# Hot-table id path: ids stay int32 from load to mask compare, with a three-slot ring, new semaphores and a new place for the loads in the sync queue

A Trainium2 kernel in raw Bass, reviewed for correctness before it was run.

## The reference

~~~python
import numpy as np
import jax
import jax.numpy as jnp
def _softmax(x, axis=-1):
    return jax.nn.softmax(x, axis=axis)
def _gelu(x):
    return jax.nn.gelu(x, approximate=True)
def _silu(x):
    return jax.nn.silu(x)
def _sigmoid(x):
    return jax.nn.sigmoid(x)
def _layernorm(x, axis=-1, eps=1e-05):
    m = jnp.mean(x, axis=axis, keepdims=True)
    v = jnp.var(x, axis=axis, keepdims=True)
    return (x - m) / jnp.sqrt(v + eps)
def _scatter_add(tgt, idx, src, axis=0):
    return tgt.at[idx].add(src)
def _segment_sum(src, seg, n):
    return jax.ops.segment_sum(src, seg, n)
kernel_name = 'mk_dlrm_tower_d1_rec_r8_0af57e'
def setup_inputs(seed: int=0):
    np.random.seed(seed)
    _w = jnp.asarray
    def _rec_inputs():
        import jax
        import jax.numpy as jnp
        _tk = jax.random.key(seed)
        ids = jnp.stack([jax.random.randint(jax.random.fold_in(_tk, 200 + f), (2048,), 0, v, jnp.int32) for f, v in enumerate([1000, 12500, 1250, 125000, 1000, 12500, 1250, 1250, 1000, 12500, 12500, 12500, 1000, 1250, 1000, 1000, 12500, 12500, 1250, 12500, 1250, 1250, 1250, 1000, 1250, 1250, 1000])], axis=1)
        tbl_0 = 0.05 * jax.random.normal(jax.random.fold_in(_tk, 500 + 0), (1000, 128), jnp.float32)
        tbl_1 = 0.05 * jax.random.normal(jax.random.fold_in(_tk, 500 + 1), (12500, 128), jnp.float32)
        tbl_2 = 0.05 * jax.random.normal(jax.random.fold_in(_tk, 500 + 2), (1250, 128), jnp.float32)
        tbl_3 = 0.05 * jax.random.normal(jax.random.fold_in(_tk, 500 + 3), (125000, 128), jnp.float32)
        tbl_4 = 0.05 * jax.random.normal(jax.random.fold_in(_tk, 500 + 4), (1000, 128), jnp.float32)
        tbl_5 = 0.05 * jax.random.normal(jax.random.fold_in(_tk, 500 + 5), (12500, 128), jnp.float32)
        tbl_6 = 0.05 * jax.random.normal(jax.random.fold_in(_tk, 500 + 6), (1250, 128), jnp.float32)
        tbl_7 = 0.05 * jax.random.normal(jax.random.fold_in(_tk, 500 + 7), (1250, 128), jnp.float32)
        tbl_8 = 0.05 * jax.random.normal(jax.random.fold_in(_tk, 500 + 8), (1000, 128), jnp.float32)
        tbl_9 = 0.05 * jax.random.normal(jax.random.fold_in(_tk, 500 + 9), (12500, 128), jnp.float32)
        tbl_10 = 0.05 * jax.random.normal(jax.random.fold_in(_tk, 500 + 10), (12500, 128), jnp.float32)
        tbl_11 = 0.05 * jax.random.normal(jax.random.fold_in(_tk, 500 + 11), (12500, 128), jnp.float32)
        tbl_12 = 0.05 * jax.random.normal(jax.random.fold_in(_tk, 500 + 12), (1000, 128), jnp.float32)
        tbl_13 = 0.05 * jax.random.normal(jax.random.fold_in(_tk, 500 + 13), (1250, 128), jnp.float32)
        tbl_14 = 0.05 * jax.random.normal(jax.random.fold_in(_tk, 500 + 14), (1000, 128), jnp.float32)
        tbl_15 = 0.05 * jax.random.normal(jax.random.fold_in(_tk, 500 + 15), (1000, 128), jnp.float32)
        tbl_16 = 0.05 * jax.random.normal(jax.random.fold_in(_tk, 500 + 16), (12500, 128), jnp.float32)
        tbl_17 = 0.05 * jax.random.normal(jax.random.fold_in(_tk, 500 + 17), (12500, 128), jnp.float32)
        tbl_18 = 0.05 * jax.random.normal(jax.random.fold_in(_tk, 500 + 18), (1250, 128), jnp.float32)
        tbl_19 = 0.05 * jax.random.normal(jax.random.fold_in(_tk, 500 + 19), (12500, 128), jnp.float32)
        tbl_20 = 0.05 * jax.random.normal(jax.random.fold_in(_tk, 500 + 20), (1250, 128), jnp.float32)
        tbl_21 = 0.05 * jax.random.normal(jax.random.fold_in(_tk, 500 + 21), (1250, 128), jnp.float32)
        tbl_22 = 0.05 * jax.random.normal(jax.random.fold_in(_tk, 500 + 22), (1250, 128), jnp.float32)
        tbl_23 = 0.05 * jax.random.normal(jax.random.fold_in(_tk, 500 + 23), (1000, 128), jnp.float32)
        tbl_24 = 0.05 * jax.random.normal(jax.random.fold_in(_tk, 500 + 24), (1250, 128), jnp.float32)
        tbl_25 = 0.05 * jax.random.normal(jax.random.fold_in(_tk, 500 + 25), (1250, 128), jnp.float32)
        tbl_26 = 0.05 * jax.random.normal(jax.random.fold_in(_tk, 500 + 26), (1000, 128), jnp.float32)
        _rk = jax.random.fold_in(_tk, 7)
        r_bottom_mlp_out = 4.13588e-05 + 0.999923 * jax.random.normal(jax.random.fold_in(_rk, 101), (2048, 128), jnp.float32)
        W_top1 = 0.0405887 * jax.random.normal(jax.random.fold_in(_tk, 801), (607, 512), jnp.float32)
        W_top2 = 0.0441942 * jax.random.normal(jax.random.fold_in(_tk, 802), (512, 256), jnp.float32)
        W_top3 = 0.0625 * jax.random.normal(jax.random.fold_in(_tk, 803), (256, 1), jnp.float32)
        b_top1 = jnp.zeros((512,), jnp.float32)
        b_top2 = jnp.zeros((256,), jnp.float32)
        return (r_bottom_mlp_out, ids, tbl_0, tbl_1, tbl_2, tbl_3, tbl_4, tbl_5, tbl_6, tbl_7, tbl_8, tbl_9, tbl_10, tbl_11, tbl_12, tbl_13, tbl_14, tbl_15, tbl_16, tbl_17, tbl_18, tbl_19, tbl_20, tbl_21, tbl_22, tbl_23, tbl_24, tbl_25, tbl_26, W_top1, b_top1, W_top2, b_top2, W_top3)
    r_bottom_mlp_out, ids, tbl_0, tbl_1, tbl_2, tbl_3, tbl_4, tbl_5, tbl_6, tbl_7, tbl_8, tbl_9, tbl_10, tbl_11, tbl_12, tbl_13, tbl_14, tbl_15, tbl_16, tbl_17, tbl_18, tbl_19, tbl_20, tbl_21, tbl_22, tbl_23, tbl_24, tbl_25, tbl_26, W_top1, b_top1, W_top2, b_top2, W_top3 = _rec_inputs()
    def _L0_rec_setup():
        import jax, jax.numpy as jnp
        import numpy as np
        NUM_FEATURES = 27
        def _tril_indices(F):
            idx = []
            for i in range(F):
                for j in range(i):
                    idx.append(i * F + j)
            return np.asarray(idx, dtype=np.int32)
        TRIL_IDX = _tril_indices(NUM_FEATURES)
        key = jax.random.key(seed)
        k1, k2 = jax.random.split(key)
        B, F, D = (8192, NUM_FEATURES, 128)
        features = jax.random.normal(k1, (B, F, D), dtype=jnp.float32)
        bottom_mlp_out = jax.random.normal(k2, (B, D), dtype=jnp.float32)
        return {'features': features, 'bottom_mlp_out': bottom_mlp_out}
    _L0_rec_all = _L0_rec_setup()
    _L0_rec_in = {k: v for k, v in _L0_rec_all.items() if k in ()}
    del _L0_rec_all
    return {'r_bottom_mlp_out': r_bottom_mlp_out, 'ids': ids, 'tbl_0': tbl_0, 'tbl_1': tbl_1, 'tbl_2': tbl_2, 'tbl_3': tbl_3, 'tbl_4': tbl_4, 'tbl_5': tbl_5, 'tbl_6': tbl_6, 'tbl_7': tbl_7, 'tbl_8': tbl_8, 'tbl_9': tbl_9, 'tbl_10': tbl_10, 'tbl_11': tbl_11, 'tbl_12': tbl_12, 'tbl_13': tbl_13, 'tbl_14': tbl_14, 'tbl_15': tbl_15, 'tbl_16': tbl_16, 'tbl_17': tbl_17, 'tbl_18': tbl_18, 'tbl_19': tbl_19, 'tbl_20': tbl_20, 'tbl_21': tbl_21, 'tbl_22': tbl_22, 'tbl_23': tbl_23, 'tbl_24': tbl_24, 'tbl_25': tbl_25, 'tbl_26': tbl_26, 'W_top1': W_top1, 'b_top1': b_top1, 'W_top2': W_top2, 'b_top2': b_top2, 'W_top3': W_top3}
def reference(r_bottom_mlp_out, ids, tbl_0, tbl_1, tbl_2, tbl_3, tbl_4, tbl_5, tbl_6, tbl_7, tbl_8, tbl_9, tbl_10, tbl_11, tbl_12, tbl_13, tbl_14, tbl_15, tbl_16, tbl_17, tbl_18, tbl_19, tbl_20, tbl_21, tbl_22, tbl_23, tbl_24, tbl_25, tbl_26, W_top1, b_top1, W_top2, b_top2, W_top3):
    import jax
    import jax.numpy as jnp
    def _L0_rec_ref(features, bottom_mlp_out):
        import jax, jax.numpy as jnp
        import numpy as np
        NUM_FEATURES = 27
        def _tril_indices(F):
            idx = []
            for i in range(F):
                for j in range(i):
                    idx.append(i * F + j)
            return np.asarray(idx, dtype=np.int32)
        TRIL_IDX = _tril_indices(NUM_FEATURES)
        B = features.shape[0]
        F = features.shape[1]
        interactions = jnp.einsum('bfd,bgd->bfg', features, features)
        interactions = interactions.reshape(B, F * F)
        x = interactions[:, TRIL_IDX]
        return jnp.concatenate([bottom_mlp_out, x], axis=1)
    e = jnp.stack([tbl_0[ids[:, 0]], tbl_1[ids[:, 1]], tbl_2[ids[:, 2]], tbl_3[ids[:, 3]], tbl_4[ids[:, 4]], tbl_5[ids[:, 5]], tbl_6[ids[:, 6]], tbl_7[ids[:, 7]], tbl_8[ids[:, 8]], tbl_9[ids[:, 9]], tbl_10[ids[:, 10]], tbl_11[ids[:, 11]], tbl_12[ids[:, 12]], tbl_13[ids[:, 13]], tbl_14[ids[:, 14]], tbl_15[ids[:, 15]], tbl_16[ids[:, 16]], tbl_17[ids[:, 17]], tbl_18[ids[:, 18]], tbl_19[ids[:, 19]], tbl_20[ids[:, 20]], tbl_21[ids[:, 21]], tbl_22[ids[:, 22]], tbl_23[ids[:, 23]], tbl_24[ids[:, 24]], tbl_25[ids[:, 25]], tbl_26[ids[:, 26]]], axis=1)
    z = _L0_rec_ref(e, r_bottom_mlp_out)
    z = z.reshape(z.shape[0], -1)
    h = jnp.concatenate([z, r_bottom_mlp_out], axis=1)
    h = jnp.maximum(h @ W_top1 + b_top1, 0.0)
    h = jnp.maximum(h @ W_top2 + b_top2, 0.0)
    y = h @ W_top3
    return y
_drawn_inputs = setup_inputs
def setup_inputs(seed=0):
    import zlib
    import numpy as np
    out = dict(_drawn_inputs(seed))
    spreads = {'b_top1': (0.0, 0.1), 'b_top2': (0.0, 0.1)}
    factors = {'tbl_0': 4.814,
     'tbl_1': 5.115,
     'tbl_2': 4.435,
     'tbl_3': 4.078,
     'tbl_4': 4.742,
     'tbl_5': 4.479,
     'tbl_6': 4.946,
     'tbl_7': 4.196,
     'tbl_8': 4.596,
     'tbl_9': 4.935,
     'tbl_10': 4.397,
     'tbl_11': 4.657,
     'tbl_12': 4.541,
     'tbl_13': 4.353,
     'tbl_14': 4.649,
     'tbl_15': 4.95,
     'tbl_16': 4.77,
     'tbl_17': 4.954,
     'tbl_18': 4.184,
     'tbl_19': 4.291,
     'tbl_20': 4.373,
     'tbl_21': 4.833,
     'tbl_22': 4.613,
     'tbl_23': 4.921,
     'tbl_24': 4.393,
     'tbl_25': 4.892,
     'tbl_26': 4.622}
    for name, (base, spread) in spreads.items():
        noise = np.random.default_rng([zlib.crc32(name.encode()), seed]).standard_normal(out[name].shape)
        drawn = base * np.exp(spread * noise) if base else spread * noise
        out[name] = jnp.asarray(drawn.astype(out[name].dtype))
    for name, factor in factors.items():
        out[name] = (out[name] * factor).astype(out[name].dtype)
    return out
~~~

## The kernel before

This version passed the check below.

~~~python
import concourse.bass as bass
from concourse import mybir
from contextlib import ExitStack
B = 2048
F = 27
D = 128
VOCAB = [1000, 12500, 1250, 125000, 1000, 12500, 1250, 1250, 1000, 12500, 12500, 12500, 1000, 1250,
         1000, 1000, 12500, 12500, 1250, 12500, 1250, 1250, 1250, 1000, 1250, 1250, 1000]
N1, N2 = 512, 256
PAIRS = F * (F - 1) // 2
ROWS = 125
SMALLEST = [f for f in range(F) if VOCAB[f] == 8 * ROWS]
NEXT = [f for f in range(F) if VOCAB[f] == 10 * ROWS]
HOT_TABLES = SMALLEST[:2] + NEXT[:1] + SMALLEST[2:]
HOT = len(HOT_TABLES)
GATHERED_TABLES = [f for f in range(F) if f not in HOT_TABLES]
GATHERED = len(GATHERED_TABLES)
ORDER = HOT_TABLES + GATHERED_TABLES
CHUNKS = [VOCAB[f] // ROWS for f in HOT_TABLES]
HALF = 128
HALVES = B // HALF
TILE = 2 * HALF
WINDOW = 4
WIDE = WINDOW * HALF
OWN = [[0, 1, 2], [3, 4], [5, 6], [7, 8]]
PARTS = 2
PIECE = 2
PIECES = [n // PIECE for n in CHUNKS]
MASKS = 8
SLOTS = 3
STAGES = 3
PAD = 32
PACK = 2
GRAM_ROWS = (PACK - 1) * PAD + F - 1
COLUMNS = 64
STRIPS = 128 // COLUMNS
STRIP = 16
SET = STRIPS * STRIP
SETS = HALF // SET
X_CHUNKS = 3
WEIGHT_LOADS = 6 + X_CHUNKS
SPLIT = 112
def spread(count, most):
    n = -(-count // most)
    sizes = [count // n + (i < count % n) for i in range(n)]
    return [(sum(sizes[:i]), size) for i, size in enumerate(sizes)]
GROUPS = spread(GATHERED, 4)
NG = len(GROUPS)
RING = 2 * NG
BLOCKS = [(F - X_CHUNKS - 3 * r, F - 1 - 3 * r) for r in range(-(-(F - 1) // X_CHUNKS))]
BLOCK_ROW = [sum(n for _, n in BLOCKS[:r]) for r in range(len(BLOCKS))]
X_ROWS = [sum(n for i, n in BLOCKS if i + c > 0) for c in range(X_CHUNKS)]
assert max(X_ROWS) <= 128
LAST = HALVES - 1
TILES = HALVES // 2
UNITS = TILES + 1
BANKS = 3
def used(n, b):
    return (n - b + BANKS - 1) // BANKS
LOOKUPS = [(k, 0, m + 1) for m in range(WINDOW) for k in OWN[m]]
FRONT = len(LOOKUPS)
AFTER = []
for h in range(LAST):
    AFTER.append([len(LOOKUPS) + i for i in range(len(OWN[h % WINDOW]))])
    LOOKUPS += [(k, h + 1, min(WINDOW, LAST - h)) for k in OWN[h % WINDOW]]
PIECES_OF = [PIECES[k] for k, _, _ in LOOKUPS]
EARLY = FRONT - NG
CASTS = [list(range(FRONT + 3, AFTER[1][1] + 1))]
for h in range(1, LAST):
    late = AFTER[h][2:] + (AFTER[h + 1][:2] if h + 1 < LAST else [])
    CASTS.append(late)
def pieces_to(n):
    return sum(PIECES_OF[:n])
def owner(piece):
    return max(n for n in range(len(LOOKUPS)) if pieces_to(n) <= piece)
FRONT_ORDER = [("lookup", n) for n in range(EARLY)]
for g in range(NG):
    FRONT_ORDER += [("transpose", 0, g), ("lookup", EARLY + g)]
FILLS = list(FRONT_ORDER)
for h in range(HALVES):
    if h > 0:
        FILLS += [("transpose", h, g) for g in range(NG)]
    if h < LAST:
        FILLS += [("lookup", n) for n in AFTER[h]]
NUMBER = {what: n for n, what in enumerate(FILLS)}
def transpose_fill(h, g):
    return NUMBER["transpose", h, g]
def lookup_fill(n):
    return NUMBER["lookup", n]
def on_scalar(fill):
    return fill < len(FRONT_ORDER) or fill % 2 == 1
def unit_columns(u):
    if u < TILES - 1:
        return u % 2, 0, TILE
    return (TILES - 1) % 2, (u - TILES + 1) * HALF, HALF
def build(nc, tables, idx_d, hot_ids_d, bottom_d, w1_d, wa_d, wb_d, b1_d, w2_d, b2_d, w3_d, ident_d, rowid_d, out_d):
    fp32, fp16, i32 = mybir.dt.float32, mybir.dt.float16, mybir.dt.int32
    f32r = mybir.dt.float32r
    ALU = mybir.AluOpType
    ACT = mybir.ActivationFunctionType
    ctx = ExitStack()
    with ctx:
        def sb(name, shape, dt):
            return ctx.enter_context(nc.sbuf_tensor(name, shape, dt))
        def ps(name, shape):
            return ctx.enter_context(nc.psum_tensor(name, shape, fp32))
        def sem(name):
            return ctx.enter_context(nc.semaphore(name))
        idx = sb("idx", [128, HALVES, GATHERED], i32)
        rows = sb("rows", [128, 2, GATHERED * D], fp32)
        eT = sb("eT", [128, HALF, PAD], fp32)
        eH = sb("eH", [128, HOT, WIDE], fp32)
        pairs = sb("pairs", [128, (F - 1) * HALF], fp32)
        x = sb("x", [128, 2, 2, X_CHUNKS * HALF], fp32)
        bottom = sb("bottom", [128, 2, TILE], fp32)
        parts = [sb(f"parts{k}", [128, PARTS, CHUNKS[k] * D], f32r) for k in range(HOT)]
        mask = sb("mask", [128, MASKS, PIECE, WIDE], f32r)
        hot_i = sb("hot_i", [128, 2, WIDE], i32)
        hot_f = sb("hot_f", [128, SLOTS, WIDE], fp16)
        rowid = sb("rowid", [128, 8 + 10], fp32)
        ident = sb("ident", [128, 128], fp32)
        w1 = sb("w1", [128, X_CHUNKS + 1, N1], fp32)
        w2 = sb("w2", [128, N1 // 128, N2], fp32)
        w3 = sb("w3", [128, N2 // 128], fp32)
        b1 = sb("b1", [128, N1 // 128], fp32)
        b2 = sb("b2", [128, N2 // 128], fp32)
        h1 = sb("h1", [128, N1 // 128, TILE], fp32)
        wb = h1[:, 0:N1 // TILE, :].rearrange("p m s -> p (m s)")
        h2 = sb("h2", [128, N2 // 128, TILE], fp32)
        y = sb("y", [1, TILE], fp32)
        col_bank = [ps(f"col_bank{b}", [128, 512]) for b in range(BANKS)]
        gram_bank = [ps(f"gram_bank{b}", [128, STRIP // PACK, 32 * PACK]) for b in range(BANKS)]
        mlp_bank = [ps(f"mlp_bank{b}", [128, 2, TILE]) for b in range(2)]
        idx_loaded = sem("idx_loaded")
        gathered = [sem(f"gathered{s}") for s in range(RING)]
        rowid_loaded = sem("rowid_loaded")
        ident_loaded = sem("ident_loaded")
        weights_loaded = sem("weights_loaded")
        w1_summed = sem("w1_summed")
        pads_cleared = sem("pads_cleared")
        table_loaded = [sem(f"table_loaded{s}") for s in range(STAGES)]
        high_made = sem("high_made")
        low_made = sem("low_made")
        hot_ids_loaded = [sem(f"hot_ids_loaded{s}") for s in range(2)]
        hot_ids_cast = sem("hot_ids_cast")
        masks_made = sem("masks_made")
        masks_used = sem("masks_used")
        col_full = [sem(f"col_full{b}") for b in range(BANKS)]
        col_copied = [sem(f"col_copied{b}") for b in range(BANKS)]
        hot_copied = sem("hot_copied")
        gram_full = [sem(f"gram_full{b}") for b in range(BANKS)]
        gram_copied = [sem(f"gram_copied{b}") for b in range(BANKS)]
        x_loaded = [sem(f"x_loaded{p}") for p in range(2)]
        bottom_loaded = [sem(f"bottom_loaded{p}") for p in range(2)]
        l1_full = sem("l1_full")
        h1_made = sem("h1_made")
        l2_full = sem("l2_full")
        h2_made = sem("h2_made")
        l3_full = sem("l3_full")
        y_made = sem("y_made")
        y_stored = sem("y_stored")
        def rows_of(h, g):
            first, size = GROUPS[g]
            return rows[:, h % 2, first * D:(first + size) * D]
        def stage_of(k):
            at = k % STAGES * 8 * D
            return pairs[:, at:at + CHUNKS[k] * D]
        def row_of(k, c):
            at = c if CHUNKS[k] == 8 else 8 + c
            return rowid[0:ROWS, at:at + 1]
        def gathered_count(h, g):
            n = h * NG + g
            return 16 * sum(GROUPS[k % NG][1] for k in range(n % RING, n + 1, RING))
        def transposed(h, g):
            n = transpose_fill(h, g)
            return eT[:, :, HOT + GROUPS[g][0]:HOT + GROUPS[g][0] + GROUPS[g][1]], \
                col_bank[n % BANKS][:, 0:GROUPS[g][1] * HALF].rearrange("p (f s) -> p s f", s=HALF)
        def looked_up(n):
            k, _, wide = LOOKUPS[n]
            first = (WINDOW - wide) * HALF if n < FRONT else 0
            return eH[:, k, first:first + wide * HALF], col_bank[lookup_fill(n) % BANKS][:, 0:wide * HALF]
        def pairs_of(s, t, j):
            a = s * SET + t * STRIP
            return pairs[0:F - 1, :].rearrange("p (g s) -> p g s", s=HALF)[:, :, a + j:a + STRIP:PACK]
        def gram_of(b, t, j):
            row = COLUMNS * t + PAD * j
            return gram_bank[b][row:row + F - 1, :, j * (F - 1):(j + 1) * (F - 1)].rearrange("p q g -> p g q")
        def x_block(h, r):
            (i, n), row = BLOCKS[r], BLOCK_ROW[r]
            c = max(0, 1 - i)
            return x[row:row + n, h // 2 % 2, h % 2, c * HALF:X_CHUNKS * HALF], \
                pairs[0:n, (i + c - 1) * HALF:(i + X_CHUNKS - 1) * HALF]
        def layer1_out(u, m):
            if u == TILES:
                return col_bank[m // 2][:, m % 2 * HALF:(m % 2 + 1) * HALF]
            _, at, size = unit_columns(u)
            return mlp_bank[m // 2][:, m % 2, at:at + size]
        def layer2_out(u, m):
            if u == TILES:
                return col_bank[2][:, m * HALF:(m + 1) * HALF]
            _, at, size = unit_columns(u)
            return mlp_bank[0][:, m, at:at + size]
        def layer3_out(u):
            if u == TILES:
                return gram_bank[0][0:1, :, :].rearrange("p q g -> p (q g)")[:, 0:HALF]
            _, _, size = unit_columns(u)
            return mlp_bank[1][0:1, 0, 0:size]
        block = ctx.enter_context(nc.Block())
        @block.gpsimd
        def _(pool):
            pool.wait_ge(idx_loaded, 16)
            for h in range(HALVES):
                for g, (first, size) in enumerate(GROUPS):
                    before = h * NG + g - RING
                    if before >= 0:
                        n = transpose_fill(before // NG, before % NG)
                        pool.wait_ge(col_full[n % BANKS], n // BANKS + 1)
                    for i in range(size):
                        f = first + i
                        pool.indirect_dma_start(
                            out=rows_of(h, g)[:, i * D:(i + 1) * D], out_offset=None, in_=tables[GATHERED_TABLES[f]],
                            in_offset=bass.IndirectOffsetOnAxis(ap=idx[:, h, f:f + 1], axis=0),
                        ).then_inc(gathered[(h * NG + g) % RING], 16)
        @block.sync
        def _(sp):
            def load_table(k):
                src = tables[HOT_TABLES[k]].rearrange("(p c) d -> p (c d)", c=CHUNKS[k])
                for a, b in ((0, SPLIT), (SPLIT, ROWS)):
                    sp.dma_start(stage_of(k)[a:b, :], src[a:b, :]).then_inc(table_loaded[k % STAGES], 16)
            def load_hot_ids(n):
                _, _, wide = LOOKUPS[n]
                if n >= 2:
                    sp.wait_ge(hot_ids_cast, n - 1)
                src = hot_ids_d[n:n + 1, 0:wide * HALF]
                sp.dma_start(hot_i[:, n % 2, 0:wide * HALF], src.broadcast_to([128, wide * HALF]))\
                    .then_inc(hot_ids_loaded[n % 2], 16)
            def load_bottom(t):
                if t >= 2:
                    sp.wait_ge(l1_full, 2 * (t - 1))
                sp.dma_start(bottom[:, t % 2, :], bottom_d[:, t * TILE:(t + 1) * TILE]).then_inc(bottom_loaded[t % 2], 16)
            def load_x(h, blocks):
                for b in range(BANKS):
                    sp.wait_ge(gram_copied[b], STRIPS * used((h + 1) * SETS, b))
                for r in blocks:
                    out, src = x_block(h, r)
                    sp.dma_start(out, src).then_inc(x_loaded[h % 2], 16)
            def store_y(t):
                sp.wait_ge(y_made, UNITS if t == TILES - 1 else t + 1)
                sp.dma_start(out_d[:, t * TILE:(t + 1) * TILE], y[:, :]).then_inc(y_stored, 16)
            sp.dma_start(idx[:, :, :].rearrange("p h f -> p (h f)"), idx_d).then_inc(idx_loaded, 16)
            load_table(0)
            load_hot_ids(0)
            sp.dma_start(rowid[:, :], rowid_d).then_inc(rowid_loaded, 16)
            load_table(1)
            load_hot_ids(1)
            load_table(2)
            sp.dma_start(ident[:, :], ident_d).then_inc(ident_loaded, 16)
            for k in range(STAGES, HOT):
                load_hot_ids(k - 1)
                sp.wait_ge(low_made, k - STAGES + 1)
                load_table(k)
            load_hot_ids(HOT - 1)
            load_hot_ids(FRONT)
            sp.dma_start(w1[:, X_CHUNKS, :], wa_d).then_inc(weights_loaded, 16)
            sp.dma_start(wb, wb_d).then_inc(weights_loaded, 16)
            for c in range(X_CHUNKS):
                sp.dma_start(w1[0:X_ROWS[c], c, :], w1_d[0:X_ROWS[c], c * N1:(c + 1) * N1]).then_inc(weights_loaded, 16)
            sp.dma_start(w2[:, :, :], w2_d.rearrange("(c p) n -> p c n", p=128)).then_inc(weights_loaded, 16)
            sp.dma_start(w3[:, :], w3_d).then_inc(weights_loaded, 16)
            sp.dma_start(b1[:, :], b1_d).then_inc(weights_loaded, 16)
            sp.dma_start(b2[:, :], b2_d).then_inc(weights_loaded, 16)
            for n in range(FRONT + 1, FRONT + 5):
                load_hot_ids(n)
            for h in range(HALVES):
                for n in CASTS[h] if h < LAST else ():
                    if n + 2 < len(LOOKUPS):
                        load_hot_ids(n + 2)
                if h % 2 == 0:
                    load_bottom(h // 2)
                    if h >= 4:
                        store_y(h // 2 - 2)
                if h == LAST:
                    store_y(TILES - 2)
                load_x(h, range(0, len(BLOCKS), 2) if h == LAST else range(len(BLOCKS)))
            store_y(TILES - 1)
            sp.wait_ge(y_stored, 16 * TILES)
        @block.scalar
        def _(act):
            def cast_ids(n):
                _, _, wide = LOOKUPS[n]
                act.wait_ge(hot_ids_loaded[n % 2], 16 * (n // 2) + 16)
                if n >= SLOTS:
                    act.wait_ge(masks_made, pieces_to(n - SLOTS + 1))
                nc.scalar.activation(hot_f[:, n % SLOTS, 0:wide * HALF], hot_i[:, n % 2, 0:wide * HALF], ACT.Copy)\
                    .then_inc(hot_ids_cast, 1)
            def make_high(k):
                act.wait_ge(table_loaded[k % STAGES], 32 * (k // STAGES) + 32)
                nc.scalar.activation(parts[k][0:ROWS, 0, :], stage_of(k)[0:ROWS, :], ACT.Copy).then_inc(high_made, 1)
            def copy_lookup(n):
                fill = lookup_fill(n)
                if on_scalar(fill):
                    act.wait_ge(col_full[fill % BANKS], fill // BANKS + 1)
                    out, src = looked_up(n)
                    nc.scalar.activation(out, src, ACT.Copy).then_inc(col_copied[fill % BANKS], 1)
            def copy_transposed(h, g):
                fill = transpose_fill(h, g)
                if on_scalar(fill):
                    act.wait_ge(col_full[fill % BANKS], fill // BANKS + 1)
                    out, src = transposed(h, g)
                    nc.scalar.activation(out, src, ACT.Copy).then_inc(col_copied[fill % BANKS], 1)
            def place_hot(h, m):
                at, first, last = (h - m - 1) % WINDOW * HALF, OWN[m][0], OWN[m][-1] + 1
                return nc.scalar.activation(eT[:, :, first:last].rearrange("p s f -> p f s"),
                                            eH[:, first:last, at:at + HALF], ACT.Copy)
            def place_early(h):
                for b in range(BANKS):
                    act.wait_ge(gram_full[b], used(h * SETS, b))
                for m in range(WINDOW):
                    if m != (h - 1) % WINDOW:
                        place_hot(h, m)
            def place_late(h):
                for n in AFTER[h - 1]:
                    fill = lookup_fill(n)
                    act.wait_ge(col_copied[fill % BANKS], fill // BANKS + 1)
                place_hot(h, (h - 1) % WINDOW).then_inc(hot_copied, 1)
            def copy_pairs(h):
                if h > 0:
                    act.wait_ge(x_loaded[(h - 1) % 2], 16 * len(BLOCKS) * ((h - 1) // 2 + 1))
                else:
                    act.wait_ge(low_made, HOT)
                for s in range(SETS):
                    n = h * SETS + s
                    act.wait_ge(gram_full[n % BANKS], n // BANKS + 1)
                    for j in range(PACK):
                        last = nc.scalar.activation(pairs_of(s, 1, j), gram_of(n % BANKS, 1, j), ACT.Copy)
                    last.then_inc(gram_copied[n % BANKS], 1)
            def relu1(u, b):
                _, at, size = unit_columns(u)
                act.wait_ge(l1_full, 2 * u + b + 1)
                if u == 0 and b == 0:
                    act.wait_ge(w1_summed, 1)
                for m in range(2 * b, 2 * b + 2):
                    last = nc.scalar.activation(h1[:, m, at:at + size], layer1_out(u, m), ACT.Relu, bias=b1[:, m:m + 1])
                last.then_inc(h1_made, 1)
            def relu2(u):
                _, at, size = unit_columns(u)
                act.wait_ge(l2_full, u + 1)
                for m in range(2):
                    last = nc.scalar.activation(h2[:, m, at:at + size], layer2_out(u, m), ACT.Relu, bias=b2[:, m:m + 1])
                last.then_inc(h2_made, 1)
            def copy_y(u):
                _, at, size = unit_columns(u)
                act.wait_ge(l3_full, u + 1)
                if u > 0:
                    act.wait_ge(y_stored, 16 * min(u, TILES - 1))
                nc.scalar.activation(y[0:1, at:at + size], layer3_out(u), ACT.Copy).then_inc(y_made, 1)
            for k in range(FRONT):
                make_high(k)
                cast_ids(k)
                if k - 2 >= EARLY:
                    copy_transposed(0, k - 2 - EARLY)
                if k >= 2:
                    copy_lookup(k - 2)
            cast_ids(FRONT)
            copy_transposed(0, NG - 2)
            copy_lookup(FRONT - 2)
            cast_ids(FRONT + 1)
            copy_transposed(0, NG - 1)
            copy_lookup(FRONT - 1)
            for b in range(BANKS):
                act.wait_ge(col_copied[b], used(len(FRONT_ORDER), b))
            for m in range(WINDOW):
                last = place_hot(0, m)
            last.then_inc(hot_copied, 1)
            cast_ids(FRONT + 2)
            act.wait_ge(weights_loaded, 16 * WEIGHT_LOADS)
            copy_pairs(0)
            for n in CASTS[0]:
                cast_ids(n)
            place_early(1)
            for n in AFTER[0]:
                copy_lookup(n)
            place_late(1)
            for h in range(1, HALVES):
                for n in CASTS[h] if h < LAST else ():
                    cast_ids(n)
                for g in range(NG):
                    copy_transposed(h, g)
                    if g == 2 and h % 2 == 0 and h >= 4:
                        copy_y(h // 2 - 2)
                    if h == LAST:
                        if g == 1:
                            relu1(TILES - 2, 1)
                        if g == 2:
                            relu2(TILES - 2)
                        if g == 3:
                            copy_y(TILES - 2)
                if h % 2 == 1 and 3 <= h < LAST:
                    relu1(h // 2 - 1, 1)
                if h < LAST:
                    copy_lookup(AFTER[h][0])
                copy_pairs(h)
                if h < LAST:
                    place_early(h + 1)
                    for n in AFTER[h][1:]:
                        copy_lookup(n)
                    place_late(h + 1)
                if h % 2 == 0 and h >= 2:
                    relu1(h // 2 - 1, 0)
                if h % 2 == 1 and 3 <= h < LAST:
                    relu2(h // 2 - 1)
            for b in range(BANKS):
                act.wait_ge(gram_copied[b], STRIPS * used(HALVES * SETS, b))
            for r in range(1, len(BLOCKS), 2):
                out, src = x_block(LAST, r)
                nc.scalar.dma_start(out, src).then_inc(x_loaded[LAST % 2], 16)
            for u in range(TILES - 1, UNITS):
                relu1(u, 0)
                relu1(u, 1)
            for u in range(TILES - 1, UNITS):
                relu2(u)
            for u in range(TILES - 1, UNITS):
                copy_y(u)
        @block.vector
        def _(dve):
            nc.vector.memset(eT[:, :, F:PAD], 0.0).then_inc(pads_cleared, 1)
            def make_masks(n, part=slice(None)):
                k, _, wide = LOOKUPS[n]
                dve.wait_ge(hot_ids_cast, n + 1)
                for c in range(PIECES_OF[n])[part]:
                    piece = pieces_to(n) + c
                    if piece >= MASKS:
                        old = owner(piece - MASKS)
                        at = piece - MASKS - pieces_to(old)
                        if at < PIECES_OF[old] - 1:
                            dve.wait_ge(masks_used, pieces_to(old) - old + at + 1)
                        else:
                            fill = lookup_fill(old)
                            dve.wait_ge(col_full[fill % BANKS], fill // BANKS + 1)
                    for i in range(PIECE):
                        last = nc.vector.tensor_scalar(
                            mask[0:ROWS, piece % MASKS, i, 0:wide * HALF], hot_f[0:ROWS, n % SLOTS, 0:wide * HALF],
                            row_of(k, c * PIECE + i), None, ALU.is_equal)
                    last.then_inc(masks_made, 1)
            def copy_lookup(n):
                fill = lookup_fill(n)
                if not on_scalar(fill):
                    dve.wait_ge(col_full[fill % BANKS], fill // BANKS + 1)
                    dve.wait_ge(hot_copied, LOOKUPS[n][1])
                    out, src = looked_up(n)
                    nc.vector.tensor_copy(out, src).then_inc(col_copied[fill % BANKS], 1)
            def copy_transposed(h, g):
                fill = transpose_fill(h, g)
                if not on_scalar(fill):
                    dve.wait_ge(col_full[fill % BANKS], fill // BANKS + 1)
                    out, src = transposed(h, g)
                    nc.vector.tensor_copy(out, src).then_inc(col_copied[fill % BANKS], 1)
            def copy_pairs(h):
                if h > 0:
                    dve.wait_ge(x_loaded[(h - 1) % 2], 16 * len(BLOCKS) * ((h - 1) // 2 + 1))
                for s in range(SETS):
                    n = h * SETS + s
                    dve.wait_ge(gram_full[n % BANKS], n // BANKS + 1)
                    for j in range(PACK):
                        last = nc.vector.tensor_copy(pairs_of(s, 0, j), gram_of(n % BANKS, 0, j))
                    last.then_inc(gram_copied[n % BANKS], 1)
            dve.wait_ge(rowid_loaded, 16)
            for k in range(HOT):
                dve.wait_ge(high_made, k + 1)
                nc.vector.tensor_tensor(parts[k][0:ROWS, 1, :], stage_of(k)[0:ROWS, :],
                                        parts[k][0:ROWS, 0, :].bitcast(fp32), ALU.subtract).then_inc(low_made, 1)
                make_masks(k)
            a, b, c = AFTER[0]
            make_masks(a)
            copy_pairs(0)
            make_masks(b)
            copy_lookup(a)
            make_masks(c)
            copy_lookup(b)
            dve.wait_ge(weights_loaded, 16 * WEIGHT_LOADS)
            nc.vector.tensor_tensor(w1[:, X_CHUNKS, :], w1[:, X_CHUNKS, :], wb, ALU.add).then_inc(w1_summed, 1)
            make_masks(AFTER[1][0])
            copy_lookup(c)
            make_masks(AFTER[1][1])
            for h in range(1, HALVES):
                for g in range(NG):
                    copy_transposed(h, g)
                if h == LAST:
                    copy_pairs(h)
                elif len(AFTER[h]) == 3:
                    a, b, c = AFTER[h]
                    make_masks(c, slice(0, PIECES_OF[c] - 1))
                    copy_lookup(a)
                    copy_pairs(h)
                    make_masks(c, slice(PIECES_OF[c] - 1, PIECES_OF[c]))
                    copy_lookup(b)
                    make_masks(AFTER[h + 1][0])
                    copy_lookup(c)
                    make_masks(AFTER[h + 1][1])
                else:
                    a, b = AFTER[h]
                    if h + 1 < LAST:
                        make_masks(AFTER[h + 1][0])
                    copy_lookup(a)
                    copy_pairs(h)
                    if h + 1 < LAST:
                        make_masks(AFTER[h + 1][1])
                    copy_lookup(b)
        @block.tensor
        def _(pe):
            def fill_free(fill):
                if fill >= BANKS:
                    pe.wait_ge(col_copied[fill % BANKS], fill // BANKS)
            def look_up(n):
                k, _, wide = LOOKUPS[n]
                fill = lookup_fill(n)
                fill_free(fill)
                if n < FRONT:
                    pe.wait_ge(low_made, k + 1)
                for c in range(CHUNKS[k]):
                    piece = pieces_to(n) + c // PIECE
                    if c % PIECE == 0:
                        pe.wait_ge(masks_made, piece + 1)
                    for part in range(PARTS):
                        last = nc.tensor.matmul(
                            col_bank[fill % BANKS][:, 0:wide * HALF], parts[k][0:ROWS, part, c * D:(c + 1) * D],
                            mask[0:ROWS, piece % MASKS, c % PIECE, 0:wide * HALF], start=(c == 0 and part == 0),
                            stop=(c == CHUNKS[k] - 1 and part == PARTS - 1))
                    if c == CHUNKS[k] - 1:
                        last.then_inc(col_full[fill % BANKS], 1)
                    elif c % PIECE == PIECE - 1:
                        last.then_inc(masks_used, 1)
            def transpose(h, g):
                fill = transpose_fill(h, g)
                pe.wait_ge(gathered[(h * NG + g) % RING], gathered_count(h, g))
                fill_free(fill)
                for i in range(GROUPS[g][1]):
                    last = nc.tensor.transpose(col_bank[fill % BANKS][:, i * HALF:(i + 1) * HALF],
                                               rows_of(h, g)[:, i * D:(i + 1) * D], ident[:, :])
                last.then_inc(col_full[fill % BANKS], 1)
            def multiply_pairs(h):
                for fill in (transpose_fill(h, NG - 2), transpose_fill(h, NG - 1)):
                    pe.wait_ge(col_copied[fill % BANKS], fill // BANKS + 1)
                pe.wait_ge(hot_copied, h + 1)
                for s in range(SETS):
                    n = h * SETS + s
                    if n >= BANKS:
                        pe.wait_ge(gram_copied[n % BANKS], STRIPS * (n // BANKS))
                    for q in range(STRIP // PACK):
                        for t in range(STRIPS):
                            a = s * SET + t * STRIP + q * PACK
                            last = nc.tensor.matmul(
                                gram_bank[n % BANKS][COLUMNS * t:COLUMNS * t + GRAM_ROWS, q, 0:PACK * (F - 1)],
                                eT[:, a:a + PACK, :].rearrange("p s f -> p (s f)")[:, 0:GRAM_ROWS],
                                eT[:, a:a + PACK, 1:F], start=True, stop=True)
                    last.then_inc(gram_full[n % BANKS], 1)
            def layer1(u, blocks):
                buf, at, size = unit_columns(u)
                for m in blocks:
                    if m == 0:
                        for half in ((0, 1) if u < TILES - 1 else (u - TILES + 1,)):
                            pe.wait_ge(x_loaded[half], 16 * len(BLOCKS) * (min(u, TILES - 1) + 1))
                        pe.wait_ge(bottom_loaded[buf], 16 * (min(u, TILES - 1) // 2 + 1))
                        if 0 < u < TILES:
                            pe.wait_ge(h2_made, u)
                    if m == 2 and 0 < u < TILES:
                        pe.wait_ge(y_made, u)
                    nc.tensor.matmul(layer1_out(u, m), w1[:, X_CHUNKS, m * 128:(m + 1) * 128], bottom[:, buf, at:at + size],
                                     start=True, stop=False)
                    for c in range(X_CHUNKS):
                        k = X_ROWS[c]
                        last = nc.tensor.matmul(layer1_out(u, m).rearrange("p (h s) -> p h s", s=HALF),
                                                w1[0:k, c, m * 128:(m + 1) * 128],
                                                x[0:k, buf, at // HALF:(at + size) // HALF, c * HALF:(c + 1) * HALF],
                                                start=False, stop=(c == X_CHUNKS - 1))
                    if m % 2 == 1:
                        last.then_inc(l1_full, 1)
            def layer2(u):
                _, at, size = unit_columns(u)
                pe.wait_ge(h1_made, 2 * u + 2)
                for m in range(N2 // 128):
                    for c in range(N1 // 128):
                        last = nc.tensor.matmul(layer2_out(u, m), w2[:, c, m * 128:(m + 1) * 128],
                                                h1[:, c, at:at + size], start=(c == 0), stop=(c == N1 // 128 - 1))
                last.then_inc(l2_full, 1)
            def layer3(u):
                _, at, size = unit_columns(u)
                pe.wait_ge(h2_made, u + 1)
                for c in range(N2 // 128):
                    last = nc.tensor.matmul(layer3_out(u), w3[:, c:c + 1], h2[:, c, at:at + size],
                                            start=(c == 0), stop=(c == N2 // 128 - 1))
                last.then_inc(l3_full, 1)
            for what, *which in FRONT_ORDER:
                if what == "lookup":
                    look_up(*which)
                else:
                    if which[1] == 0:
                        pe.wait_ge(ident_loaded, 16)
                    transpose(*which)
            pe.wait_ge(pads_cleared, 1)
            multiply_pairs(0)
            for n in AFTER[0]:
                look_up(n)
            for h in range(1, LAST):
                transpose(h, 0)
                transpose(h, 1)
                if h % 2 == 0 and h >= 4:
                    layer3(h // 2 - 2)
                if h % 2 == 1 and h >= 3:
                    layer1(h // 2 - 1, [3])
                for g in range(2, NG):
                    transpose(h, g)
                look_up(AFTER[h][0])
                multiply_pairs(h)
                for n in AFTER[h][1:]:
                    look_up(n)
                if h == 1:
                    pe.wait_ge(weights_loaded, 16 * WEIGHT_LOADS)
                    pe.wait_ge(w1_summed, 1)
                if h % 2 == 0 and h >= 2:
                    layer1(h // 2 - 1, range(3))
                if h % 2 == 1 and h >= 3:
                    layer2(h // 2 - 1)
            transpose(LAST, 0)
            transpose(LAST, 1)
            layer1(TILES - 2, [3])
            transpose(LAST, 2)
            layer2(TILES - 2)
            transpose(LAST, 3)
            layer3(TILES - 2)
            transpose(LAST, 4)
            multiply_pairs(LAST)
            layer1(TILES - 1, range(4))
            layer1(TILES, range(4))
            layer2(TILES - 1)
            layer2(TILES)
            layer3(TILES - 1)
            layer3(TILES)
def kernel(**inputs):
    import numpy as np
    import concourse.bacc as bacc
    from concourse.bass_utils import run_bass_kernel_spmd
    nc = bacc.Bacc("TRN2", target_bir_lowering=False, num_devices=1)
    arrays = {}
    def put(name, a):
        a = np.ascontiguousarray(a)
        arrays[name] = a
        return nc.dram_tensor(name, a.shape, mybir.dt.from_np(a.dtype), kind="ExternalInput").ap()
    ids = np.asarray(inputs["ids"])
    w_top1 = np.asarray(inputs["W_top1"])
    w1_pairs = np.zeros((max(X_ROWS), X_CHUNKS, N1), w_top1.dtype)
    for (first, n), row in zip(BLOCKS, BLOCK_ROW):
        for i in range(max(first, 1), first + X_CHUNKS):
            for j in range(i):
                a, b = max(ORDER[i], ORDER[j]), min(ORDER[i], ORDER[j])
                w1_pairs[row + j, i - first] = w_top1[D + a * (a - 1) // 2 + b]
    hot_ids = np.zeros((len(LOOKUPS), WIDE), ids.dtype)
    for n, (k, first, wide) in enumerate(LOOKUPS):
        hot_ids[n, 0:wide * HALF] = ids[first * HALF:(first + wide) * HALF, HOT_TABLES[k]]
    row_ids = [np.arange(128 * c, dtype=np.float32).reshape(128, c) for c in (8, 10)]
    tables = [put(f"in_tbl_{f}", inputs[f"tbl_{f}"]) for f in range(F)]
    args = [
        put("in_gather_ids", ids[:, GATHERED_TABLES].reshape(HALVES, HALF, GATHERED).transpose(1, 0, 2).reshape(HALF, -1)),
        put("in_hot_ids", hot_ids),
        put("in_bottom", np.asarray(inputs["r_bottom_mlp_out"]).T),
        put("in_w1_pairs", w1_pairs.reshape(-1, X_CHUNKS * N1)),
        put("in_w1_bottom_a", w_top1[0:D]),
        put("in_w1_bottom_b", w_top1[D + PAIRS:]),
        put("in_b1", np.asarray(inputs["b_top1"]).reshape(N1 // 128, 128).T),
        put("in_w2", inputs["W_top2"]),
        put("in_b2", np.asarray(inputs["b_top2"]).reshape(N2 // 128, 128).T),
        put("in_w3", np.asarray(inputs["W_top3"]).reshape(N2 // 128, 128).T),
        put("in_identity", np.eye(128, dtype=np.float32)),
        put("in_row_of_chunk", np.concatenate(row_ids, axis=1)),
    ]
    out = nc.dram_tensor("out_y", (1, B), mybir.dt.float32, kind="ExternalOutput").ap()
    build(nc, tables, *args, out)
    r = run_bass_kernel_spmd(nc, [arrays], core_ids=[0])
    return r.results[0]["out_y"].reshape(B, 1)
~~~

## The change

The change drops the Scalar-engine pass that turned each hot-table id row from int32 into fp16. Vector now compares the int32 ids in `hot_i` directly with the fp32 row numbers when it builds the one-hot masks. `hot_i` becomes a ring of `SLOTS` slots, each with its own load semaphore, and a slot is refilled once `masks_made` shows that its masks are built. This takes 43 small activations off Scalar and removes one cross-engine hop per lookup; the id loads for each half's successor are queued after that half's `load_x`.

~~~diff
--- before.py
+++ after.py
@@ -64,12 +64,8 @@
     AFTER.append([len(LOOKUPS) + i for i in range(len(OWN[h % WINDOW]))])
     LOOKUPS += [(k, h + 1, min(WINDOW, LAST - h)) for k in OWN[h % WINDOW]]
 PIECES_OF = [PIECES[k] for k, _, _ in LOOKUPS]
 EARLY = FRONT - NG
-CASTS = [list(range(FRONT + 3, AFTER[1][1] + 1))]
-for h in range(1, LAST):
-    late = AFTER[h][2:] + (AFTER[h + 1][:2] if h + 1 < LAST else [])
-    CASTS.append(late)
 def pieces_to(n):
     return sum(PIECES_OF[:n])
 def owner(piece):
     return max(n for n in range(len(LOOKUPS)) if pieces_to(n) <= piece)
@@ -93,9 +89,9 @@
     if u < TILES - 1:
         return u % 2, 0, TILE
     return (TILES - 1) % 2, (u - TILES + 1) * HALF, HALF
 def build(nc, tables, idx_d, hot_ids_d, bottom_d, w1_d, wa_d, wb_d, b1_d, w2_d, b2_d, w3_d, ident_d, rowid_d, out_d):
-    fp32, fp16, i32 = mybir.dt.float32, mybir.dt.float16, mybir.dt.int32
+    fp32, i32 = mybir.dt.float32, mybir.dt.int32
     f32r = mybir.dt.float32r
     ALU = mybir.AluOpType
     ACT = mybir.ActivationFunctionType
     ctx = ExitStack()
@@ -114,10 +110,9 @@
         x = sb("x", [128, 2, 2, X_CHUNKS * HALF], fp32)
         bottom = sb("bottom", [128, 2, TILE], fp32)
         parts = [sb(f"parts{k}", [128, PARTS, CHUNKS[k] * D], f32r) for k in range(HOT)]
         mask = sb("mask", [128, MASKS, PIECE, WIDE], f32r)
-        hot_i = sb("hot_i", [128, 2, WIDE], i32)
-        hot_f = sb("hot_f", [128, SLOTS, WIDE], fp16)
+        hot_i = sb("hot_i", [128, SLOTS, WIDE], i32)
         rowid = sb("rowid", [128, 8 + 10], fp32)
         ident = sb("ident", [128, 128], fp32)
         w1 = sb("w1", [128, X_CHUNKS + 1, N1], fp32)
         w2 = sb("w2", [128, N1 // 128, N2], fp32)
@@ -140,10 +135,9 @@
         pads_cleared = sem("pads_cleared")
         table_loaded = [sem(f"table_loaded{s}") for s in range(STAGES)]
         high_made = sem("high_made")
         low_made = sem("low_made")
-        hot_ids_loaded = [sem(f"hot_ids_loaded{s}") for s in range(2)]
-        hot_ids_cast = sem("hot_ids_cast")
+        hot_ids_loaded = [sem(f"hot_ids_loaded{s}") for s in range(SLOTS)]
         masks_made = sem("masks_made")
         masks_used = sem("masks_used")
         col_full = [sem(f"col_full{b}") for b in range(BANKS)]
         col_copied = [sem(f"col_copied{b}") for b in range(BANKS)]
@@ -228,13 +222,13 @@
                 for a, b in ((0, SPLIT), (SPLIT, ROWS)):
                     sp.dma_start(stage_of(k)[a:b, :], src[a:b, :]).then_inc(table_loaded[k % STAGES], 16)
             def load_hot_ids(n):
                 _, _, wide = LOOKUPS[n]
-                if n >= 2:
-                    sp.wait_ge(hot_ids_cast, n - 1)
+                if n >= SLOTS:
+                    sp.wait_ge(masks_made, pieces_to(n - SLOTS + 1))
                 src = hot_ids_d[n:n + 1, 0:wide * HALF]
-                sp.dma_start(hot_i[:, n % 2, 0:wide * HALF], src.broadcast_to([128, wide * HALF]))\
-                    .then_inc(hot_ids_loaded[n % 2], 16)
+                sp.dma_start(hot_i[:, n % SLOTS, 0:wide * HALF], src.broadcast_to([128, wide * HALF]))\
+                    .then_inc(hot_ids_loaded[n % SLOTS], 16)
             def load_bottom(t):
                 if t >= 2:
                     sp.wait_ge(l1_full, 2 * (t - 1))
                 sp.dma_start(bottom[:, t % 2, :], bottom_d[:, t * TILE:(t + 1) * TILE]).then_inc(bottom_loaded[t % 2], 16)
@@ -259,41 +253,33 @@
                 load_hot_ids(k - 1)
                 sp.wait_ge(low_made, k - STAGES + 1)
                 load_table(k)
             load_hot_ids(HOT - 1)
-            load_hot_ids(FRONT)
             sp.dma_start(w1[:, X_CHUNKS, :], wa_d).then_inc(weights_loaded, 16)
             sp.dma_start(wb, wb_d).then_inc(weights_loaded, 16)
             for c in range(X_CHUNKS):
                 sp.dma_start(w1[0:X_ROWS[c], c, :], w1_d[0:X_ROWS[c], c * N1:(c + 1) * N1]).then_inc(weights_loaded, 16)
             sp.dma_start(w2[:, :, :], w2_d.rearrange("(c p) n -> p c n", p=128)).then_inc(weights_loaded, 16)
             sp.dma_start(w3[:, :], w3_d).then_inc(weights_loaded, 16)
             sp.dma_start(b1[:, :], b1_d).then_inc(weights_loaded, 16)
             sp.dma_start(b2[:, :], b2_d).then_inc(weights_loaded, 16)
-            for n in range(FRONT + 1, FRONT + 5):
+            for n in range(FRONT, AFTER[1][0]):
                 load_hot_ids(n)
             for h in range(HALVES):
-                for n in CASTS[h] if h < LAST else ():
-                    if n + 2 < len(LOOKUPS):
-                        load_hot_ids(n + 2)
                 if h % 2 == 0:
                     load_bottom(h // 2)
                     if h >= 4:
                         store_y(h // 2 - 2)
                 if h == LAST:
                     store_y(TILES - 2)
                 load_x(h, range(0, len(BLOCKS), 2) if h == LAST else range(len(BLOCKS)))
+                if h + 1 < LAST:
+                    for n in AFTER[h + 1]:
+                        load_hot_ids(n)
             store_y(TILES - 1)
             sp.wait_ge(y_stored, 16 * TILES)
         @block.scalar
         def _(act):
-            def cast_ids(n):
-                _, _, wide = LOOKUPS[n]
-                act.wait_ge(hot_ids_loaded[n % 2], 16 * (n // 2) + 16)
-                if n >= SLOTS:
-                    act.wait_ge(masks_made, pieces_to(n - SLOTS + 1))
-                nc.scalar.activation(hot_f[:, n % SLOTS, 0:wide * HALF], hot_i[:, n % 2, 0:wide * HALF], ACT.Copy)\
-                    .then_inc(hot_ids_cast, 1)
             def make_high(k):
                 act.wait_ge(table_loaded[k % STAGES], 32 * (k // STAGES) + 32)
                 nc.scalar.activation(parts[k][0:ROWS, 0, :], stage_of(k)[0:ROWS, :], ACT.Copy).then_inc(high_made, 1)
             def copy_lookup(n):
@@ -355,36 +341,28 @@
                     act.wait_ge(y_stored, 16 * min(u, TILES - 1))
                 nc.scalar.activation(y[0:1, at:at + size], layer3_out(u), ACT.Copy).then_inc(y_made, 1)
             for k in range(FRONT):
                 make_high(k)
-                cast_ids(k)
                 if k - 2 >= EARLY:
                     copy_transposed(0, k - 2 - EARLY)
                 if k >= 2:
                     copy_lookup(k - 2)
-            cast_ids(FRONT)
             copy_transposed(0, NG - 2)
             copy_lookup(FRONT - 2)
-            cast_ids(FRONT + 1)
             copy_transposed(0, NG - 1)
             copy_lookup(FRONT - 1)
             for b in range(BANKS):
                 act.wait_ge(col_copied[b], used(len(FRONT_ORDER), b))
             for m in range(WINDOW):
                 last = place_hot(0, m)
             last.then_inc(hot_copied, 1)
-            cast_ids(FRONT + 2)
             act.wait_ge(weights_loaded, 16 * WEIGHT_LOADS)
             copy_pairs(0)
-            for n in CASTS[0]:
-                cast_ids(n)
             place_early(1)
             for n in AFTER[0]:
                 copy_lookup(n)
             place_late(1)
             for h in range(1, HALVES):
-                for n in CASTS[h] if h < LAST else ():
-                    cast_ids(n)
                 for g in range(NG):
                     copy_transposed(h, g)
                     if g == 2 and h % 2 == 0 and h >= 4:
                         copy_y(h // 2 - 2)
@@ -425,9 +403,9 @@
         def _(dve):
             nc.vector.memset(eT[:, :, F:PAD], 0.0).then_inc(pads_cleared, 1)
             def make_masks(n, part=slice(None)):
                 k, _, wide = LOOKUPS[n]
-                dve.wait_ge(hot_ids_cast, n + 1)
+                dve.wait_ge(hot_ids_loaded[n % SLOTS], 16 * (n // SLOTS) + 16)
                 for c in range(PIECES_OF[n])[part]:
                     piece = pieces_to(n) + c
                     if piece >= MASKS:
                         old = owner(piece - MASKS)
@@ -438,9 +416,9 @@
                             fill = lookup_fill(old)
                             dve.wait_ge(col_full[fill % BANKS], fill // BANKS + 1)
                     for i in range(PIECE):
                         last = nc.vector.tensor_scalar(
-                            mask[0:ROWS, piece % MASKS, i, 0:wide * HALF], hot_f[0:ROWS, n % SLOTS, 0:wide * HALF],
+                            mask[0:ROWS, piece % MASKS, i, 0:wide * HALF], hot_i[0:ROWS, n % SLOTS, 0:wide * HALF],
                             row_of(k, c * PIECE + i), None, ALU.is_equal)
                     last.then_inc(masks_made, 1)
             def copy_lookup(n):
                 fill = lookup_fill(n)
~~~

## The check

The check is the build for the chip, then a run in the instruction-level simulator with its race detector on. The run must end, and the outputs must be finite and agree with the reference within bounds. The ways it can end:

A. it passes
B. a data race: two accesses to the same memory (SBUF, PSUM or DRAM) that nothing orders, a PSUM bank conflict among them
C. a semaphore race: a wait that different increments can meet, or an increment or clear that is not ordered with a wait and can change what the wait sees
D. deadlock or hang: instructions wait on each other for ever, whether the build finds the cycle, the simulator stops, or the run times out
E. NaN or inf turns up in an output or on the way
F. wrong values: finite, but they differ from the reference by more than the check allows
G. a read of memory that was never written or still holds another tile's data, or an access out of bounds
H. the build refuses the kernel: no space, an operand or instruction that the hardware rules do not allow, or a check of the builder such as low-precision accumulation
I. the chip stops the program with an error

## The review, before the run

**Sizes.** HOT = 9, PIECES = 4 except 5 for k = 2, FRONT = 9 and NG = 5. AFTER[0] = [9,10,11], AFTER[1] = [12,13], AFTER[2] = [14,15], and there are 43 lookups. SETS = 4, STRIPS = 2, BANKS = 3.

**Slot reuse in `hot_i`.** SP writes slot n%3 and Vector reads it. The refill waits `masks_made >= pieces_to(n - SLOTS + 1)`, so every mask of lookup n-3 is built. Vector builds pieces strictly in number order, the split `make_masks(c, slice(...))` included. Safe.

**Load counts.** Lookup n waits for `16 * (n // SLOTS) + 16` on semaphore n%3, which is exactly the loads n%3, …, n. Load n+3 cannot be issued before the masks of n exist, so two loads never share a semaphore in flight. Safe.

**Numerics.** Vector converts int32 input to fp32, exact below 2^24 (the Trainium skill, "VectorE: DVE Perf Modes"). Ids are at most 1249. The pointer scalar is fp32 as before. A builder rule against int32 beside an fp32 scalar is a small doubt.

**Space.** `hot_f` (3 KiB per partition) goes and `hot_i` grows by 2 KiB. Safe.

**Front order.** Load k-1 sits before `load_table(k)` and waits for masks of lookup k-4. Those masks need only earlier tables and earlier PE lookups. Loads 9, 10 and 11 wait for masks through 6, 7 and 8, all made in the front loop. No cycle.

**Steady-state order of the SP queue: least trust.** SP is one in-order queue. In the loop it now runs `load_x(h, ...)` and then `for n in AFTER[h + 1]: load_hot_ids(n)`. `load_x(h)` first waits, for every bank, `gram_copied[b] >= STRIPS * used((h + 1) * SETS, b)`. That means both Scalar and Vector have finished `copy_pairs(h)`.

Trip h = 0: Vector runs `make_masks(9)`, then `copy_pairs(0)`. Id row 9 was loaded before the loop, so `load_x(0)` passes and rows 12 and 13 are loaded.

Trip h = 1: AFTER[1] has two entries, so Vector takes the `else` branch. It runs `make_masks(AFTER[h + 1][0])`, which is lookup 14, then `copy_lookup(a)`, and only then `copy_pairs(h)`.

- Lookup 14 waits for `hot_ids_loaded[2] >= 16 * 4 + 16 = 80`. Loads 2, 5, 8 and 11 give 64; load 14 supplies the rest.
- SP issues load 14 only after `load_x(1)`.
- `load_x(1)` waits on bank 0 for 2 * used(8, 0) = 6. Bank 0 holds sets 0, 3 and 6. Half 0 gives 4 and Scalar's copy of set 6 gives 1, so it stops at 5. The sixth is Vector's copy of set 6, inside `copy_pairs(1)`.

Vector waits for SP's load 14, and SP waits for Vector's `copy_pairs(1)`. No other increment reaches either semaphore. PE also stops in `multiply_pairs(1)`: set 7 in bank 1 needs `gram_copied[1] >= 4`, and Vector's copy of set 4 is missing. Scalar then waits for set 7's `gram_full`.

The removed schedule loaded two rows further ahead. Its `CASTS[0]` = [12,13] issued loads 14 and 15 before `load_x(0)`. The new schedule lost that lead, while Vector's order still needs the next half's first id row before the current half's pair copies. Loading `AFTER[h + 1]` before `load_x(h)` would remove this cycle: loads 14 and 15 wait only for masks of 11 and 12, which are made before trip 1.

**Other waits.** `weights_loaded`, `w1_summed`, `bottom_loaded`, `x_loaded` and `col_copied` keep their counts. No reader of `hot_ids_cast` or `hot_f` remains.

Nothing found would stop the program earlier, short of a refused int32 compare.

Chances: A 2%, B 1%, C 1%, D 92%, E 0%, F 1%, G 0%, H 3%, I 0%.

Forecast: D.

## The result

The version deadlocked.

~~~text
DeadlockException: Deadlock detected!
simulate(): machine quiescent with 42 timeline(s) still parked — deadlock:
  core 0 I-1065: parked on SemWait { wait: SyncWait { sync_type: semaphore, id: 136, ant_name: Some("gram_copied0"), wait_mode: sem_ge_imm, wait_value: Some(6), wait_reg: None }, receive_overhead_ns: 0 }
  core 0 I-1425: parked on SemWait { wait: SyncWait { sync_type: semaphore, id: 134, ant_name: Some("gram_full1"), wait_mode: sem_ge_imm, wait_value: Some(3), wait_reg: None }, receive_overhead_ns: 8 }
  core 0 I-1426: parked on DeviceAcquire { device: Engine { engine: Activation, component: WAIT_STAGE }, role: OTHER, parts: DeviceParts { mask: 65535, mode: 0 } }
  core 0 I-1429: parked on DeviceAcquire { device: Engine { engine: Activation, component: WAIT_STAGE }, role: OTHER, parts: DeviceParts { mask: 65535, mode: 0 } }
  core 0 I-2180: parked on SemWait { wait: SyncWait { sync_type: semaphore, id: 123, ant_name: Some("hot_ids_loaded2"), wait_mode: sem_ge_imm, wait_value: Some(80), wait_reg: None }, receive_overhead_ns: 11 }
  core 0 I-281: parked on SemWait { wait: SyncWait { sync_type: semaphore, id: 126, ant_name: Some("col_full0"), wait_mode: sem_ge_imm, wait_value: Some(9), wait_reg: None }, receive_overhead_ns: 8 }
  core 0 I-3352: parked on DeviceAcquire { device: Engine { engine: PE, component: WAIT_STAGE }, role: OTHER, parts: DeviceParts { mask: 65535, mode: 0 } }
  core 0 I-3352: parked on SemWait { wait: SyncWait { sync_type: semaphore, id: 137, ant_name: Some("gram_copied1"), wait_mode: sem_ge_imm, wait_value: Some(4), wait_reg: None }, receive_overhead_ns: 29 }
  core 0 I-3353: parked on DeviceAcquire { device: Engine { engine: PE, component: WAIT_STAGE }, role: OTHER, parts: DeviceParts { mask: 65535, mode: 0 } }
  core 0 I-3354: parked on DeviceAcquire { device: Engine { engine: PE, component: WAIT_STAGE }, role: OTHER, parts: DeviceParts { mask: 65535, mode: 0 } }
  core 0 I-3355: parked on DeviceAcquire { device: Engine { engine: PE, component: WAIT_STAGE }, role: OTHER, parts: DeviceParts { mask: 65535, mode: 0 } }
  core 0 I-3356: parked on DeviceAcquire { device: Engine { engine: PE, component: WAIT_STAGE }, role: OTHER, parts: DeviceParts { mask: 65535, mode: 0 } }
  core 0 I-3357: parked on DeviceAcquire { device: Engine { engine: PE, component: WAIT_STAGE }, role: OTHER, parts: DeviceParts { mask: 65535, mode: 0 } }
  core 0 I-3358: parked on DeviceAcquire { device: Engine { engine: PE, component: WAIT_STAGE }, role: OTHER, parts: DeviceParts { mask: 65535, mode: 0 } }
[cut]
~~~

## The repair

A later version passed the same check. Against the failing version:

~~~diff
--- before.py
+++ after.py
@@ -262,7 +262,7 @@
             sp.dma_start(w3[:, :], w3_d).then_inc(weights_loaded, 16)
             sp.dma_start(b1[:, :], b1_d).then_inc(weights_loaded, 16)
             sp.dma_start(b2[:, :], b2_d).then_inc(weights_loaded, 16)
-            for n in range(FRONT, AFTER[1][0]):
+            for n in range(FRONT, AFTER[1][1] + 1):
                 load_hot_ids(n)
             for h in range(HALVES):
                 if h % 2 == 0:
@@ -273,7 +273,7 @@
                     store_y(TILES - 2)
                 load_x(h, range(0, len(BLOCKS), 2) if h == LAST else range(len(BLOCKS)))
                 if h + 1 < LAST:
-                    for n in AFTER[h + 1]:
+                    for n in AFTER[h + 1][2:] + (AFTER[h + 2][:2] if h + 2 < LAST else []):
                         load_hot_ids(n)
             store_y(TILES - 1)
             sp.wait_ge(y_stored, 16 * TILES)
~~~

## Which parts matter

Each of these was run through the same check:

- only the part of the repair at lines 265 to 265 (from `for n in range(FRONT, AFTER[1][0]):`) of the failing version: failed with a data race ("RaceCondition: Single-core race (core 0) / WRITE(hot_i) without proper synchronization with prior op READ(hot_i) which is DVE instruction #128, but this WRITE is only synchronized with DVE instructions through #108. The current op is SDMA packets on HWDGE queue of SP (qSPDynamicHW) engines 0,1,2,3,4,5,6,7,8,9,10,11,12,13,14,15 (#54 on engine 0). / Prior Instruction I-2162 : DVE TensorScalarPtr out=[dt.float32r@mask_set+5632:[[8192, 125], [1, 512]]] in=[dt.int32@hot_i_set:[[1536, 125], [1, 512]], dt.float32@rowid_set+7:[[18, 125], [1, 1]]] op0=AluOpType.i")
- only the part of the repair at lines 276 to 276 (from `for n in AFTER[h + 1]:`) of the failing version: deadlocked, as before

## Why

**Fault.** The fault is in where the SP queue issues the id loads. SP is one in-order queue, and in the failing version each trip up to h = 13 runs `load_x(h, ...)` and then `for n in AFTER[h + 1]: load_hot_ids(n)`. In trip h = 1 Vector needs one of those id rows before the pair copies that `load_x(h)` waits for.

**Code order in trip h = 1.** `AFTER[1]` is [12, 13], so Vector takes the `else` branch:

- Vector: `make_masks(AFTER[h + 1][0])`, which is lookup 14, then `copy_lookup(a)`, then `copy_pairs(h)`.
- SP: `load_x(1)`, then load 14, then load 15.

**Vector waits for SP.** `make_masks(14)` waits for `hot_ids_loaded[2]` to reach 16 * (14 // 3) + 16 = 80. Loads 2, 5, 8 and 11 give 64, and load 14 stands behind `load_x(1)`. The log shows this as I-2180, parked on `hot_ids_loaded2` with value 80.

**SP waits for Vector.** `load_x(1)` waits on bank 0 for 2 * used(8, 0) = 6. Sets 0 and 3 give four increments and Scalar's copy of set 6 gives a fifth. The sixth is Vector's copy of set 6, which stands behind `make_masks(14)`. The log shows this as I-1065, parked on `gram_copied0` with value 6.

**The rest follows.**

- PE waits for `gram_copied1` at 4 before set 7, because Vector's copy of set 4 is missing.
- Scalar waits for `gram_full1` at 3, which is set 7.
- The wait for `col_full0` at 9 is fill 24, `transpose(2, 0)`. By that count it is GpSimd holding back the gathers of half 4.

Trip h = 0 escaped because Vector builds masks 9 before `copy_pairs(0)`, and row 9 is loaded before the loop. The version before the change issued loads 14 and 15 in trip 0, ahead of `load_x(0)`. That lead was lost with `CASTS`.

**Repair.** The line in the loop breaks the cycle. Trip 0 now issues `AFTER[2][:2]`, rows 14 and 15, after `load_x(0)` and ahead of `load_x(1)`. Their slot waits need masks 11 and 12, which Vector builds before trip 1. The third entry of a three-entry half stays one trip ahead, which suffices because its masks are first built in that half's own trip.

The line before the loop keeps the shifted schedule complete. Trip 0 no longer loads rows 12 and 13, so they move into `range(FRONT, AFTER[1][1] + 1)`. Together the lines cure the order, and neither is idle.

**The parts, run alone.** Line 265 alone loads rows 12 and 13 twice. The reported read uses `rowid_set+7`, slot 0 of `hot_i` and mask offset 5632 (piece 53). That is the last mask of lookup 12. Counting Vector's operations from the `memset` makes it #128, and the last mask of lookup 10 #108. SP had seen #108 through the wait of the first load 13. The repeated load 12 asks for no more, so its write races with the read. By the code the original cycle would still follow, since slot 2 still has only 64; the run did not get there.

Line 276 alone never loads 12 and 13. By counting, Vector stops before the loop at `make_masks(12)`, with 64 of 80 on slot 0. SP issues load 14 and stops at load 15, which waits for masks 12. That is a different cycle from the first. The run says only that it deadlocked, and its message is not printed.

**Not settled.** The first log is cut. By the code the other two-entry halves before h = 14 have the same inversion, but the run never reached them.

## On a chip

The chip would hang as well: the cycle is made only of the kernel's own semaphore waits and of each engine's instruction order, so no timing lets either side pass. The Trainium skill, "Debugging Trainium Hangs", names an unsatisfiable set of semaphore waits as a usual cause of a kernel hang, and the execute would end at its timeout; no chip run is shown.

## The review in hindsight

The review was right on the letter, the trip and the two ends of the cycle. The deciding step was to list Vector's order in the `else` branch, "lookup 14, then `copy_lookup(a)`, and only then `copy_pairs(h)`", beside SP's order of `load_x(1)` before load 14, and then to count 64 against 80 and 5 against 6. The log shows both wait values, and also the PE and Scalar waits it predicted for set 7.

Its small doubt about an int32 compare beside an fp32 scalar is closed, since the repaired version keeps that compare and passes. Its suggested cure, loading `AFTER[h + 1]` before `load_x(h)`, differs from the repair used and was not run.

## What to carry to other kernels

When loads move within an in-order queue, list for each consumer trip what the consumer does before and after it needs the loaded data. A load must not sit behind a wait that only a later step of that same consumer can satisfy. When an intermediate stage such as a cast is removed, work out how many items ahead the old schedule ran and compare it with the new one. When a schedule is shifted by one trip, change the prologue with it: here one half of the shift loaded a row twice and raced, and the other half deadlocked.
